# CoPE attention stage: order of the output-projection and row-sum jobs, their read counts, and which engine clears the query row

A Trainium2 kernel in raw Bass, reviewed for correctness before it was run.

## The reference

~~~python
import numpy as np
import jax
import jax.numpy as jnp
def _softmax(x, axis=-1):
    return jax.nn.softmax(x, axis=axis)
def _gelu(x):
    return jax.nn.gelu(x, approximate=True)
def _silu(x):
    return jax.nn.silu(x)
def _sigmoid(x):
    return jax.nn.sigmoid(x)
def _layernorm(x, axis=-1, eps=1e-05):
    m = jnp.mean(x, axis=axis, keepdims=True)
    v = jnp.var(x, axis=axis, keepdims=True)
    return (x - m) / jnp.sqrt(v + eps)
def _scatter_add(tgt, idx, src, axis=0):
    return tgt.at[idx].add(src)
def _segment_sum(src, seg, n):
    return jax.ops.segment_sum(src, seg, n)
kernel_name = 'mk_lm_tower_d1_tok_ids1024_r4_6ead93'
def setup_inputs(seed: int=0):
    np.random.seed(seed)
    _w = jnp.asarray
    def _rec_inputs():
        import jax
        import jax.numpy as jnp
        _rk = jax.random.key(seed)
        x = jax.random.randint(jax.random.fold_in(_rk, 1), (4, 1024), 0, 2000, jnp.int32)
        return x
    x = _rec_inputs()
    def _L0_tok_setup():
        import jax, jax.numpy as jnp
        import numpy as np
        EMB_DIM = 256
        HIDDEN_DIM = 256
        VOCAB = 2000
        N_HEADS = 4
        HEAD_DIM = HIDDEN_DIM // N_HEADS
        BATCH = 8
        SEQ = 512
        def _pos_encoding(seq_len, d_model):
            pos = jnp.arange(seq_len, dtype=jnp.float32)[:, None]
            div = jnp.exp(jnp.arange(0, d_model, 2, dtype=jnp.float32) * (-np.log(10000.0) / d_model))
            ang = pos * div
            pe = jnp.zeros((seq_len, d_model), jnp.float32)
            pe = pe.at[:, 0::2].set(jnp.sin(ang)).at[:, 1::2].set(jnp.cos(ang))
            return pe
        def _layernorm(x, eps=1e-05):
            mu = jnp.mean(x, axis=-1, keepdims=True)
            var = jnp.var(x, axis=-1, keepdims=True)
            return (x - mu) / jnp.sqrt(var + eps)
        key = jax.random.key(seed)
        ks = jax.random.split(key, 10)
        input_ids = jax.random.randint(ks[0], (BATCH, SEQ), 0, VOCAB)
        emb_table = jax.random.normal(ks[1], (VOCAB, EMB_DIM), jnp.float32) * 0.02
        s = 1.0 / np.sqrt(EMB_DIM)
        Wq = jax.random.uniform(ks[2], (N_HEADS, EMB_DIM, HEAD_DIM), jnp.float32, -s, s)
        Wk = jax.random.uniform(ks[3], (N_HEADS, EMB_DIM, HEAD_DIM), jnp.float32, -s, s)
        Wv = jax.random.uniform(ks[4], (N_HEADS, EMB_DIM, HEAD_DIM), jnp.float32, -s, s)
        bq = jax.random.uniform(ks[5], (N_HEADS, HEAD_DIM), jnp.float32, -s, s)
        bk = jax.random.uniform(ks[6], (N_HEADS, HEAD_DIM), jnp.float32, -s, s)
        bv = jax.random.uniform(ks[7], (N_HEADS, HEAD_DIM), jnp.float32, -s, s)
        sh = 1.0 / np.sqrt(HIDDEN_DIM)
        Wf = jax.random.uniform(ks[8], (HIDDEN_DIM, HIDDEN_DIM), jnp.float32, -sh, sh)
        bf = jax.random.uniform(ks[9], (HIDDEN_DIM,), jnp.float32, -sh, sh)
        return {'input_ids': input_ids, 'is_first': 1, 'emb_table': emb_table, 'Wq': Wq, 'bq': bq, 'Wk': Wk, 'bk': bk, 'Wv': Wv, 'bv': bv, 'Wf': Wf, 'bf': bf}
    _L0_tok_all = _L0_tok_setup()
    _L0_tok_in = {k: v for k, v in _L0_tok_all.items() if k in ('emb_table', 'Wq', 'bq', 'Wk', 'bk', 'Wv', 'bv', 'Wf', 'bf')}
    del _L0_tok_all
    def _L0_attn_setup():
        import jax, jax.numpy as jnp
        import numpy as np
        HEADS = 16
        DIM_HEAD = 64
        T_MAX = DIM_HEAD
        def _cope(q, sim, pos_emb):
            G = jax.nn.sigmoid(sim)
            P = jnp.flip(jnp.cumsum(jnp.flip(G, axis=-1), axis=-1), axis=-1)
            P = jnp.minimum(P, T_MAX - 1)
            P_floor = jnp.floor(P)
            P_ceil_i = jnp.ceil(P).astype(jnp.int32)
            P_floor_i = P_floor.astype(jnp.int32)
            E = jnp.einsum('bnc,ct->bnt', q, pos_emb)
            E_ceil = jnp.take_along_axis(E, P_ceil_i, axis=-1)
            E_floor = jnp.take_along_axis(E, P_floor_i, axis=-1)
            w = P - P_floor
            return w * E_ceil + (1.0 - w) * E_floor
        key = jax.random.key(seed)
        ks = jax.random.split(key, 6)
        B, N, D = (1, 512, 256)
        inner = HEADS * DIM_HEAD
        return {'x': jax.random.normal(ks[0], (B, N, D), dtype=jnp.float32), 'Wq': jax.random.normal(ks[1], (D, inner), dtype=jnp.float32) * 0.02, 'Wkv': jax.random.normal(ks[2], (D, 2 * inner), dtype=jnp.float32) * 0.02, 'Wout': jax.random.normal(ks[3], (inner, D), dtype=jnp.float32) * 0.02, 'b_out': jnp.zeros((D,), dtype=jnp.float32), 'pos_emb': jax.random.normal(ks[4], (DIM_HEAD, T_MAX), dtype=jnp.float32) * 0.02}
    _L0_attn_all = _L0_attn_setup()
    _L0_attn_in = {k: v for k, v in _L0_attn_all.items() if k in ('Wq', 'Wkv', 'Wout', 'b_out', 'pos_emb')}
    del _L0_attn_all
    def _L0_ffn_setup():
        import jax, jax.numpy as jnp
        import numpy as np
        B, T, D, FF, E, TOP_K = (4, 512, 256, 1024, 8, 2)
        key = jax.random.key(seed)
        k0, k1, k2, k3 = jax.random.split(key, 4)
        x = jax.random.normal(k0, (B, T, D), dtype=jnp.float32)
        router_w = jax.random.normal(k1, (E, D), dtype=jnp.float32) * D ** (-0.5)
        w1 = jax.random.normal(k2, (E, D, FF), dtype=jnp.float32) * D ** (-0.5)
        w2 = jax.random.normal(k3, (E, FF, D), dtype=jnp.float32) * FF ** (-0.5)
        return {'x': x, 'router_w': router_w, 'w1': w1, 'w2': w2}
    _L0_ffn_all = _L0_ffn_setup()
    _L0_ffn_in = {k: v for k, v in _L0_ffn_all.items() if k in ('router_w', 'w1', 'w2')}
    del _L0_ffn_all
    return {'x': x, 'L0_tok_emb_table': _L0_tok_in['emb_table'], 'L0_tok_Wq': _L0_tok_in['Wq'], 'L0_tok_bq': _L0_tok_in['bq'], 'L0_tok_Wk': _L0_tok_in['Wk'], 'L0_tok_bk': _L0_tok_in['bk'], 'L0_tok_Wv': _L0_tok_in['Wv'], 'L0_tok_bv': _L0_tok_in['bv'], 'L0_tok_Wf': _L0_tok_in['Wf'], 'L0_tok_bf': _L0_tok_in['bf'], 'L0_attn_Wq': _L0_attn_in['Wq'], 'L0_attn_Wkv': _L0_attn_in['Wkv'], 'L0_attn_Wout': _L0_attn_in['Wout'], 'L0_attn_b_out': _L0_attn_in['b_out'], 'L0_attn_pos_emb': _L0_attn_in['pos_emb'], 'L0_ffn_router_w': _L0_ffn_in['router_w'], 'L0_ffn_w1': _L0_ffn_in['w1'], 'L0_ffn_w2': _L0_ffn_in['w2']}
def reference(x, L0_tok_emb_table, L0_tok_Wq, L0_tok_bq, L0_tok_Wk, L0_tok_bk, L0_tok_Wv, L0_tok_bv, L0_tok_Wf, L0_tok_bf, L0_attn_Wq, L0_attn_Wkv, L0_attn_Wout, L0_attn_b_out, L0_attn_pos_emb, L0_ffn_router_w, L0_ffn_w1, L0_ffn_w2):
    import jax
    import jax.numpy as jnp
    def _L0_tok_ref(input_ids, is_first, emb_table, Wq, bq, Wk, bk, Wv, bv, Wf, bf):
        import jax, jax.numpy as jnp
        import numpy as np
        EMB_DIM = 256
        HIDDEN_DIM = 256
        VOCAB = 2000
        N_HEADS = 4
        HEAD_DIM = HIDDEN_DIM // N_HEADS
        BATCH = 8
        SEQ = 512
        def _pos_encoding(seq_len, d_model):
            pos = jnp.arange(seq_len, dtype=jnp.float32)[:, None]
            div = jnp.exp(jnp.arange(0, d_model, 2, dtype=jnp.float32) * (-np.log(10000.0) / d_model))
            ang = pos * div
            pe = jnp.zeros((seq_len, d_model), jnp.float32)
            pe = pe.at[:, 0::2].set(jnp.sin(ang)).at[:, 1::2].set(jnp.cos(ang))
            return pe
        def _layernorm(x, eps=1e-05):
            mu = jnp.mean(x, axis=-1, keepdims=True)
            var = jnp.var(x, axis=-1, keepdims=True)
            return (x - mu) / jnp.sqrt(var + eps)
        B, S = input_ids.shape
        if is_first == 1:
            x = emb_table[input_ids] + _pos_encoding(S, EMB_DIM)[None]
        else:
            x = input_ids
        q = jnp.einsum('bse,hed->bhsd', x, Wq) + bq[:, None, :]
        k = jnp.einsum('bse,hed->bhsd', x, Wk) + bk[:, None, :]
        v = jnp.einsum('bse,hed->bhsd', x, Wv) + bv[:, None, :]
        scores = jnp.einsum('bhsd,bhtd->bhst', q, k) / 4.0
        attn = jax.nn.softmax(scores, axis=2)
        z = jnp.einsum('bhst,bhtd->bhsd', attn, v)
        z = z.transpose(0, 2, 1, 3).reshape(B, S, HIDDEN_DIM)
        z = _layernorm(z + x)
        zz = jax.nn.relu(z) @ Wf + bf
        return _layernorm(z + zz)
    def _L0_attn_ref(x, Wq, Wkv, Wout, b_out, pos_emb):
        import jax, jax.numpy as jnp
        import numpy as np
        HEADS = 16
        DIM_HEAD = 64
        T_MAX = DIM_HEAD
        def _cope(q, sim, pos_emb):
            G = jax.nn.sigmoid(sim)
            P = jnp.flip(jnp.cumsum(jnp.flip(G, axis=-1), axis=-1), axis=-1)
            P = jnp.minimum(P, T_MAX - 1)
            P_floor = jnp.floor(P)
            P_ceil_i = jnp.ceil(P).astype(jnp.int32)
            P_floor_i = P_floor.astype(jnp.int32)
            E = jnp.einsum('bnc,ct->bnt', q, pos_emb)
            E_ceil = jnp.take_along_axis(E, P_ceil_i, axis=-1)
            E_floor = jnp.take_along_axis(E, P_floor_i, axis=-1)
            w = P - P_floor
            return w * E_ceil + (1.0 - w) * E_floor
        B, N, D = x.shape
        h, d = (HEADS, DIM_HEAD)
        scale = d ** (-0.5)
        q = x @ Wq
        kv = x @ Wkv
        k, v = jnp.split(kv, 2, axis=-1)
        def to_heads(t):
            return t.reshape(B, N, h, d).transpose(0, 2, 1, 3).reshape(B * h, N, d)
        q, k, v = (to_heads(q), to_heads(k), to_heads(v))
        sim = jnp.einsum('bid,bjd->bij', q, k) * scale
        sim = sim + _cope(q, sim, pos_emb)
        attn = jax.nn.softmax(sim, axis=-1)
        out = jnp.einsum('bij,bjd->bid', attn, v)
        out = out.reshape(B, h, N, d).transpose(0, 2, 1, 3).reshape(B, N, h * d)
        return out @ Wout + b_out
    def _L0_ffn_ref(x, router_w, w1, w2):
        import jax, jax.numpy as jnp
        import numpy as np
        B, T, D, FF, E, TOP_K = (4, 512, 256, 1024, 8, 2)
        b, t, d = x.shape
        e, k = (router_w.shape[0], TOP_K)
        xf = x.reshape(-1, d)
        n = xf.shape[0]
        logits = xf @ router_w.T
        topv, topi = jax.lax.top_k(logits, k)
        topw = jax.nn.softmax(topv.astype(jnp.float32), axis=-1).astype(x.dtype)
        idx_flat = topi.reshape(-1)
        w_flat = topw.reshape(-1)
        sort_idx = jnp.argsort(idx_flat)
        src = jnp.repeat(jnp.arange(n), k)
        rev = src[sort_idx]
        sw = w_flat[sort_idx]
        perm = xf[rev]
        chunks = perm.reshape(e, n * k // e, d)
        h = jax.nn.gelu(jnp.einsum('ecd,edf->ecf', chunks, w1), approximate=False)
        y = jnp.einsum('ecf,efd->ecd', h, w2).reshape(n * k, d)
        y = y * sw[:, None]
        out = jnp.zeros((n, d), dtype=x.dtype).at[rev].add(y)
        return out.reshape(b, t, d)
    h = _L0_tok_ref(x, 1, L0_tok_emb_table, L0_tok_Wq, L0_tok_bq, L0_tok_Wk, L0_tok_bk, L0_tok_Wv, L0_tok_bv, L0_tok_Wf, L0_tok_bf)
    h = h + _L0_attn_ref(_layernorm(h, axis=-1), L0_attn_Wq, L0_attn_Wkv, L0_attn_Wout, L0_attn_b_out, L0_attn_pos_emb)
    h = h + _L0_ffn_ref(_layernorm(h, axis=-1), L0_ffn_router_w, L0_ffn_w1, L0_ffn_w2)
    return h
_drawn_inputs = setup_inputs
def setup_inputs(seed=0):
    import zlib
    import numpy as np
    out = dict(_drawn_inputs(seed))
    spreads = {'L0_attn_b_out': (0.0, 0.1)}
    factors = {'L0_tok_bq': 8.0, 'L0_attn_pos_emb': 6.402}
    for name, (base, spread) in spreads.items():
        noise = np.random.default_rng([zlib.crc32(name.encode()), seed]).standard_normal(out[name].shape)
        drawn = base * np.exp(spread * noise) if base else spread * noise
        out[name] = jnp.asarray(drawn.astype(out[name].dtype))
    for name, factor in factors.items():
        out[name] = (out[name] * factor).astype(out[name].dtype)
    return out
~~~

## The kernel before

This version passed the check below.

Parts that the change does not touch are left out, as marked.

~~~python
from contextlib import ExitStack
import concourse.bass as bass
from concourse import mybir
F32 = mybir.dt.float32
I32 = mybir.dt.int32
U32 = mybir.dt.uint32
ALU = mybir.AluOpType
ACT = mybir.ActivationFunctionType
AX = mybir.AxisListType.X
ds = bass.ds
P = 128
B, S, D = 4, 1024, 256
R = B * S
T = S // P
NT = R // P
KC = D // P
HB = 512
H1, DH = 4, 64
H2 = 16
NPAIR = B * H2 // 2
EPS = 1e-5
TMAX = DH
E, FF, TOPK = 8, 1024, 2
NR = R * TOPK
FC = FF // P
# ... lines 26 to 49 left out
def token_stage(nc, keep, ids, emb, pos, wq, bq, wk, bk, wv, bv, wf, bf, b_out):
    with ExitStack() as ctx:
        def sb(name, shape, dt=F32):
            return ctx.enter_context(nc.sbuf_tensor(name, shape, dt))
        def sem(name):
            return ctx.enter_context(nc.semaphore(name))
# ... lines 56 to 73 left out
        work = [ctx.enter_context(nc.psum_tensor(f"work1_{i}", [P, HB], F32)) for i in range(2)]
        score = [ctx.enter_context(nc.psum_tensor(f"score1_{i}", [P, S], F32)) for i in range(2)]
        zp = ctx.enter_context(nc.psum_tensor("zp1", [P, S], F32))
# ... lines 77 to 125 left out
        def _(dve):
# ... lines 127 to 130 left out
            with dve.Fori(0, B) as b:
                dve_links = Count(dve, s_c, b * N_LINKS1)
                dve.wait_ge(s_batch, b + 1)
                nc.vector.tensor_tensor(x[:, :, :], rows[:, ds(b * T, T), :], pos_sb[:, :, :], ALU.add).then_inc(s_x, 1)
                for t in range(T // 2):
                    dve.wait_ge(s_vp, b * n_dve + t + 1)
# ... lines 137 to 142 left out
                def head_max(h):
                    for t in range(T):
# ... lines 145 to 147 left out
                        dve.wait_ge(s_mx, b * H1 * T + k + 1)
                        nc.vector.tensor_scalar(nmx[:, h % 2, t:t + 1], mx[:, t:t + 1], -0.25, None, ALU.mult).then_inc(s_max, 1)
                def head_values(h):
                    dve.wait_ge(s_exp, b * H1 * T + (h + 1) * T)
                    dve_links.link(nc.vector.reciprocal(rsum[:, :], ssum[:, h % 2, :]))
                    nc.vector.tensor_tensor(
                        vs[:, h % 2, :, :], v[:, :, h * DH:(h + 1) * DH],
                        rsum[:, :].rearrange("p (t o) -> p t o", o=1).to_broadcast([P, T, DH]), ALU.mult).then_inc(s_vs, 1)
                for h in range(H1):
                    head_max(h)
# ... lines 158 to 188 left out
        def _(act):
            act.wait_ge(s_w, n_w)
            with act.Fori(0, B) as b:
                def empty(j, dst, func=ACT.Copy, **kw):
                    act.wait_ge(s_tr, b * n_act + done_before(j, "act") + 1)
                    nc.scalar.activation(dst, work[j % nb][:, :], func, **kw).then_inc(s_xT, 1)
# ... lines 195 to 215 left out
                for g in range(2):
                    act.wait_ge(s_z, b * 2 * T + (g + 1) * T)
                    nc.scalar.activation(xT[:, g, :], zp[:, :], ACT.Copy).then_inc(s_zc, 1)
                def root(i):
                    act.wait_ge(s_var, b * 3 + i + 1)
# ... lines 221 to 232 left out
        def _(pe):
            pe.wait_ge(s_w, n_w)
            with pe.Fori(0, B) as b:
                def bank(j):
                    k = j - nb
                    if k >= 0:
                        who = jobs[k][3]
                        pe.wait_ge(s_xT if who == "act" else s_v,
                                   b * (n_act if who == "act" else n_dve) + done_before(k, who) + 1)
                    return work[j % nb]
# ... lines 243 to 329 left out
PER, RISE = 5, 2
BLOCKS = (TMAX // RISE)
TAIL = BLOCKS * PER
BODY = S - TAIL
# ... lines 334 to 342 left out
        l += 1
HINGES = hinge_blocks()
N_RELU = 4
POOL = [1, 2, 3, 5, 6, 8, 9, 11, 13]
N_POOL = len(POOL)
CHECK_AT = 2
GROUPS = T
RING = 4
NBANK = 6
SLOTS = 4
def cope_tables():
    import numpy as np
    low = RISE * (np.arange(TAIL) // PER)
    most = np.full(TAIL, 1e30, np.float32)
    for a in range(BLOCKS):
        covered = max((l for l, a0, a1 in HINGES if a0 <= a < a1), default=0)
        if RISE * a + covered < TMAX - 1:
            most[a * PER:(a + 1) * PER] = covered + 1
    return np.stack([(0.5 * (np.arange(TAIL) + 1) - low).astype(np.float32), most])
def cope_stage(nc, keep, a, saved):
    with ExitStack() as ctx:
        def sb(name, shape, dt=F32):
            return ctx.enter_context(nc.sbuf_tensor(name, shape, dt))
        def sem(name):
            return ctx.enter_context(nc.semaphore(name))
# ... lines 368 to 397 left out
        bank = [ctx.enter_context(nc.psum_tensor(f"bank{i}", [P, HB], F32)) for i in range(NBANK)]
        pv = ctx.enter_context(nc.psum_tensor("pv", [P, S], F32))
# ... lines 400 to 420 left out
        def slot_plan(s):
# ... lines 422 to 424 left out
            for m in range(1, GROUPS):
                g = [("sT", s, 2 * m + h, "act") for h in range(2)]
                if m == 1:
                    g += [("tt", s, i, "act") for i in (2, 3)]
                g += [("body", nxt, i, "dve") for i in body_jobs(m)]
                if m in (3, 5, 7):
                    g += [("PV", s, m // 2 - 1)]
                if m in (1, 3):
                    g += pair_jobs(nnxt)[m // 2] if s % 2 == 0 else pair_jobs(nxt)[2 + m // 2]
                if m == GROUPS - 1:
                    tails = tail_jobs(nnxt)
                    g += tails[:2] + [("PV", s, T // 2 - 1)] + tails[2:]
                    g += [("sum", s, 0, "dve")] + [("out", s, i, "dve") for i in range(4)]
                plan.append(g)
            return plan
        pro_plan = [[j for js in pair_jobs(0) for j in js] + tail_jobs(0)]
        pro_plan += [[("body", 0, i, "dve") for i in body_jobs(m)] for m in range(GROUPS)]
        pro_plan[5][0:0] = tail_jobs(1)
        body_plan = [slot_plan(s) for s in range(SLOTS)]
        def is_job(x):
            return x[0] != "PV"
        pro = [j for g in pro_plan for j in g]
# ... lines 447 to 466 left out
        class Place:
            def __init__(self, eng, part, it):
                self.eng, self.part, self.it = eng, part, it
            def at(self, who, n, part=None):
                part = part or self.part
                if part == "pro":
                    return n
                return n_pro[who] + self.it * n_turn[who] + n
            def job(self, j):
                return info[(self.part, j)]
            def head(self, sem, s, per, n):
                n += s * per + (per if sem in (s_pvm, s_es, s_copied, s_zero) else 0)
                assert n > 0
                self.eng.wait_ge(sem, n if self.part == "pro" else self.it * (SLOTS * per) + n)
        def pe_take(w, j):
            b, _, before = w.job(j)
            if before is None and w.part == "pro":
                return bank[b]
            part, prev = before
            who, n = prev[3], info[before][1]
            if part == w.part:
                w.eng.wait_ge(s_ra if who == "act" else s_rd, w.at(who, n))
            else:
                total = (n_pro if part == "pro" else n_turn)[who]
                w.eng.wait_ge(s_ra if who == "act" else s_rd, w.at(who, n - total))
            return bank[b]
        def pe_need(w, part, j):
            who, n = j[3], info[(part, j)][1]
            w.eng.wait_ge(s_ra if who == "act" else s_rd, w.at(who, n, part))
        def pe_job(w, j, b_of):
            kind, s, i, who = j
            ps = pe_take(w, j)
            if kind in ("pq", "pk", "pv"):
                x = ("pq", "pk", "pv").index(kind)
                for c in range(KC):
                    last = nc.tensor.matmul(ps[:, :], w_in[:, x, c, :], hT[:, c, ds(b_of * S + i * HB, HB)],
                                            start=(c == 0), stop=(c == KC - 1))
            elif kind == "vtr":
# ... lines 505 to 534 left out
            elif kind == "out":
                for n in range(2):
                    t = 2 * i + n
                    last = nc.tensor.matmul(ps[:, n * D:(n + 1) * D], prod[:, t * P:(t + 1) * P], wout[s][:, :], start=True, stop=True)
            last.then_inc(s_fa if who == "act" else s_fd, 1)
            return last
        block = ctx.enter_context(nc.Block())
# ... lines 542 to 548 left out
        def _(pe):
# ... lines 550 to 559 left out
            with pe.Fori(0, NPAIR // 2) as it:
                w = Place(pe, "turn", it)
                for s in range(SLOTS):
                    for gi, g in enumerate(body_plan[s]):
                        for j in g:
# ... lines 565 to 581 left out
                                pe_need(w, "turn", ("row", s, 1, "act"))
                            if j[0] == "pq" and j[2] == 0:
                                pe.wait_ge(s_w, it * (2 * 48) + 48 * (2 + s // 2))
                            if j[0] == "tail" and j[2] == 0:
                                if s % 2 == 0:
                                    pe_need(w, "turn", ("pk", (s + 2) % SLOTS, 1, "act"))
                                w.head(s_zero, s, 1, 0)
                            if j[0] == "out" and j[2] == 0:
                                pe.wait_ge(s_wo, it * (2 * 64) + 64 * (1 + s // 2))
                            if j[0] == "sum":
                                w.head(s_es, s, T - 1, T - 1)
                                w.head(s_copied, s, 1, 1)
                            b_of = pe.snap(pair_place(it, s)[0]) if j[0] in ("pq", "pk", "pv") else 0
                            pe_job(w, j, b_of)
        def act_read(w, j):
            b, n, _ = w.job(j)
            w.eng.wait_ge(s_fa, w.at("act", n))
            return bank[b]
        def act_job(w, j):
            kind, s, i, _ = j
            ps = act_read(w, j)
# ... lines 603 to 627 left out
            elif kind == "sT":
                m = i // 2
                last = nc.scalar.activation(ex[m % RING][:, half], ps[:, :], ACT.Exp)
            last.then_inc(s_ra, 1)
        def groups_of_hinges(m):
            cuts = [0, 3, 5, 8, 11, 15, 19, len(HINGES), len(HINGES)]
            return range(cuts[m], cuts[m + 1])
        N_PART = N_POOL + 1
        OWN = [n for n in range(1, len(HINGES)) if n not in POOL]
        N_DVE = len(OWN)
# ... lines 638 to 661 left out
            w.head(s_gate, s, 1, 1)
            nc.scalar.activation(gate[:, :, :], above[:, :, :], ACT.Relu, scale=-1.0, accum_out=breach[:, s % 2, 0:1]).then_inc(s_seen, 1)
            w.head(s_seen, s, 3, 1)
            nc.scalar.activation(gate[:, :, :], over[:, :, :], ACT.Relu, accum_out=breach[:, s % 2, 1:2]).then_inc(s_seen, 1)
            w.head(s_seen, s, 3, 2)
            nc.scalar.activation(gate[:, :, 0], above[:, :, TAIL - 1], ACT.Relu, scale=-1.0, bias=lack[:, :],
                                 accum_out=breach[:, s % 2, 2:3]).then_inc(s_seen, 1)
        def copy_products(w, s):
            w.head(s_pvm, s, T // 2, T // 2)
            n = info[("turn", ("out", (s - 1) % SLOTS, 3, "dve"))][1]
            w.eng.wait_ge(s_rd, w.at("dve", n if s else n - n_turn["dve"]))
            nc.scalar.activation(prod[:, :], pv[:, :], ACT.Copy).then_inc(s_copied, 1)
        def ring_free(w, s, m):
            w.head(s_pvm, s, T // 2, (m - RING) // 2 + 1)
            w.head(s_es, s, T - 1, max(m - RING, 1) if m >= RING else m + 1 - RING)
        def tail_exp(w, s):
            w.head(s_m, s, 1, 1)
            for t in range(T):
                last = nc.scalar.activation(f[s % 2][:, t, :], f[s % 2][:, t, :], ACT.Exp, bias=nmax[s % 2][:, t:t + 1])
            last.then_inc(s_xt, 1)
        @block.scalar
        def _(act):
# ... lines 684 to 697 left out
            with act.Fori(0, NPAIR // 2) as it:
                w = Place(act, "turn", it)
                for s in range(SLOTS):
                    for gi, g in enumerate(body_plan[s]):
                        for j in g:
# ... lines 703 to 710 left out
                                w.head(s_gate, s, 1, 2)
                                w.head(s_seen, s, 3, 6)
                            if j[0] == "tt" and j[2] == 2:
                                w.eng.wait_ge(s_ra, w.at("act", w.job(("sT", s, 3, "act"))[1]))
                            act_job(w, j)
                        if gi != GROUPS - 2:
                            act_hinges(w, s + 1, gi)
                        if gi == CHECK_AT:
                            act_check(w, s + 1)
                    tail_exp(w, s + 1)
        def low_of(tab, a0, a1, l):
            first = RISE * a0 + l
            return tab[:, :, first:RISE * (a1 - 1) + l + 1:RISE].rearrange("p t (a o) -> p t a o", o=1)\
                .to_broadcast([P, T, a1 - a0, PER])
        def blocks(ap, a0, a1):
            return ap[:, :, a0 * PER:a1 * PER].rearrange("p t (a r) -> p t a r", r=PER)
        def dve_first(w, s, part, link):
            e = s % 2
            if part == 0:
                w.eng.wait_ge(s_ra, after_copy(w, s, ("tail", s % SLOTS, 2, "act")))
                if s:
                    w.head(s_seen, s, 3, 0)
# ... lines 733 to 736 left out
                nc.vector.scalar_tensor_tensor(above[:, :, :], above[:, :, :], 0.5,
                                               table[:, 0:1, :].to_broadcast([P, T, TAIL]), ALU.mult, ALU.add).then_inc(s_p, 1)
            else:
                w.head(s_p, s, 1, 1)
# ... lines 741 to 744 left out
        N_FIRST = 2
# ... lines 746 to 764 left out
        def dve_full(w, j):
            b, n, _ = w.job(j)
            w.eng.wait_ge(s_fd, w.at("dve", n))
            return bank[b]
        def dve_job(w, j, rows_at=None):
            kind, s, i, _ = j
            ps = dve_full(w, j)
# ... lines 772 to 776 left out
            elif kind == "out":
                for n in range(2):
                    row = rows[:, ds(rows_at[n], 1), :].rearrange("p o d -> p (o d)")
                    last = nc.vector.scalar_tensor_tensor(row, ps[:, n * D:(n + 1) * D], rcol[:, 2 * i + n:2 * i + n + 1], row,
                                                          ALU.mult, ALU.add)
            last.then_inc(s_rd, 1)
        def dve_last(w, s, link):
            e = s % 2
# ... lines 785 to 788 left out
            link(nc.vector.tensor_reduce(tmax[:, :], f[e][:, :, :], AX, ALU.max))
            w.eng.wait_ge(s_rd, w.at("dve", w.job(("body", s % SLOTS, 2 * T - 1, "dve"))[1]))
            link(nc.vector.tensor_tensor(bm[:, :], bmax[:, :, 0], bmax[:, :, 1], ALU.max))
            link(nc.vector.tensor_tensor(bm[:, :], bm[:, :], ent[e][:, :, TMAX - 1], ALU.add))
# ... lines 793 to 795 left out
        N_LAST = 6
        per_head = N_FIRST + N_DVE + N_LAST
        @block.vector
        def _(dve):
# ... lines 800 to 802 left out
            for ap, val in ((one[:, :], 1.0), (zero[:, :], 0.0), (slope[:, :, TMAX - 1:TMAX], 0.0),
                            (found[:, :], 0.0), (pos[DH:P, :], 0.0),
                            (lack[:, :], float(TMAX - 1 - RISE * (BLOCKS - 1)))):
                nc.vector.memset(ap, val).then_inc(s_set, 1)
            nc.vector.memset(carry[:, :, :], 1.0).then_inc(s_ones, 1)
            dve.wait_ge(s_ones, SLOTS + 1)
            for s in range(SLOTS):
                nc.vector.memset(k[s][DH:DH + 1, :], 1.0).then_inc(s_set, 1)
# ... lines 811 to 827 left out
            with dve.Fori(0, NPAIR // 2) as it:
                w = Place(dve, "turn", it)
                for s in range(SLOTS):
# ... lines 831 to 833 left out
                            if j[0] == "body":
                                dve_job(w, j)
                        if gi == 0:
                            dve_first(w, s + 1, 1, chain.link)
                        dve_hinges(w, s + 1, gi, chain.link)
                        if gi == GROUPS - 2:
                            dve_last(w, s + 1, chain.link)
                    if s == 0:
                        dve.wait_ge(s_saved, 16)
                    for j in body_plan[s][-1]:
                        if j[0] == "sum":
                            dve_job(w, j)
                            dve_first(w, s + 2, 0, chain.link)
                            w.eng.wait_ge(s_rd, w.at("dve", w.job(j)[1]))
                        elif j[0] == "out":
                            dve_job(w, j, [dve.snap(((it * 2 + s // 2) // (H2 // 2)) * T + 2 * j[2] + n) for n in range(2)])
            nc.vector.tensor_reduce(keep.excess[:, :], found[:, :], AX, ALU.max).then_inc(s_rev, 1)
            dve.wait_ge(s_rev, 1)
        @block.gpsimd
        def _(pool):
            def prepare(w, s):
                e = s % 2
                w.eng.wait_ge(s_ra, after_copy(w, s, ("ent", s % SLOTS, 0, "act")))
                if w.part == "turn":
                    w.head(s_dadd, s, N_DVE, 0)
# ... lines 859 to 881 left out
                        cols = slice(a0 * PER, a1 * PER)
                        nc.gpsimd.tensor_tensor(pieces[:, :, cols], pieces[:, :, cols],
                                                relu[n % N_RELU][:, 0:T * (a1 - a0) * PER].rearrange("p (t c) -> p t c", t=T),
                                                ALU.add).then_inc(s_padd, 1)
                    if m and w.part == "turn":
                        add_exp(w, s - 1, m)
            def add_exp(w, s, m):
                w.eng.wait_ge(s_ra, w.at("act", info[("turn", ("tt", s, 3, "act") if m == 1 else ("sT", s, 2 * m + 1, "act"))][1]))
                if m == 1:
                    n = info[("turn", ("sum", (s - 1) % SLOTS, 0, "dve"))][1]
                    w.eng.wait_ge(s_rd, w.at("dve", n if s else n - n_turn["dve"]))
                    nc.gpsimd.tensor_tensor(esum[:, :], ex[0][:, :], ex[1][:, :], ALU.add).then_inc(s_es, 1)
                else:
                    w.head(s_es, s, T - 1, m - 1)
                    nc.gpsimd.tensor_tensor(esum[:, :], esum[:, :], ex[m % RING][:, :], ALU.add).then_inc(s_es, 1)
            pool.wait_ge(s_set, N_SET2)
            pool.wait_ge(s_const, 16 * 3)
            pool.sem_inc(s_zero, 1)
            pool.sem_inc(s_copied, 1)
            pool.sem_inc(s_pvm, T // 2)
            pool.sem_inc(s_es, T - 1)
            prepare(Place(pool, "pro", 0), 0)
            pool_hinges(Place(pool, "pro", 0), 0)
            with pool.Fori(0, NPAIR // 2) as it:
                w = Place(pool, "turn", it)
                for s in range(SLOTS):
                    prepare(w, s + 1)
                    pool_hinges(w, s + 1)
                    pool.wait_ge(s_ra, w.at("act", info[("turn", ("sT", s, 2 * T - 1, "act"))][1]))
                    w.head(s_es, s, T - 1, T - 1)
                    z = zero[DH:DH + 1, 0:1].to_broadcast([1, S])
                    nc.gpsimd.tensor_tensor(q[s][DH:DH + 1, :], z, z, ALU.add).then_inc(s_zero, 1)
                    w.head(s_zero, s, 1, 1)
        def weights_used(s):
            if s == 2:
                return info[("turn", ("pv", 2, 1, "act"))][1]
            return info[("pro", ("pv", 0, 1, "act"))][1] - n_pro["act"]
        @block.sync
        def _(sp):
            sp.dma_start(saved.rearrange("(t p) d -> p t d", p=P), rows[:, :, :]).then_inc(s_saved, 16)
            sp.dma_start(pos[0:DH, :], a["L0_attn_pos_emb"]).then_inc(s_const, 16)
            sp.dma_start(table[:, :, :].rearrange("p a c -> p (a c)"), a["tables"].rearrange("a c -> (a c)").partition_broadcast(P)).then_inc(s_const, 16)
            sp.dma_start(keep.minus[:, :], a["minus"].partition_broadcast(P)).then_inc(s_const, 16)
            wq_r = a["L0_attn_Wq"].rearrange("(c p) n -> p c n", p=P)
# ... lines 926 to 929 left out
            def out_weights(even, odd, s):
                for e, at in enumerate((even, odd)):
                    for half in (slice(0, DH), slice(DH, P)):
                        sp.dma_start(wout[s + e][half, :], a["L0_attn_Wout"][ds(at, DH), :]).then_inc(s_wo, 16)
            pair_weights(0)
            out_weights(0, DH, 0)
            with sp.Fori(0, NPAIR // 2) as it:
                w = Place(sp, "turn", it)
                for s in (0, 2):
                    _, hp = pair_place(it, s)
                    col, odd = sp.snap(hp * P), sp.snap(hp * P + DH)
                    sp.wait_ge(s_ra, w.at("act", weights_used(s)))
                    pair_weights(col)
                    sp.wait_ge(s_ra, w.at("act", info[("turn", ("row", s, 1, "act"))][1]))
                    out_weights(col, odd, (s + 2) % SLOTS)
            sp.wait_ge(s_saved, 16)
# ... lines 946 to 948 left out
def verdict_stage(nc, keep):
    with ExitStack() as ctx:
        line = ctx.enter_context(nc.psum_tensor("line", [1, P], F32))
        low = ctx.enter_context(nc.sbuf_tensor("lowest", [1, 2], F32))
        s_line, s_low, s_is, s_flag = (ctx.enter_context(nc.semaphore(x)) for x in
# ... lines 954 to 956 left out
        def _(pe):
            nc.tensor.matmul(line[:, :], keep.excess[:, :], keep.ident[:, :], start=True, stop=True).then_inc(s_line, 1)
        @block.vector
        def _(dve):
            dve.wait_ge(s_line, 1)
            nc.vector.tensor_reduce(low[:, 0:1], line[:, :], AX, ALU.max).then_inc(s_low, 1)
            dve.wait_ge(s_low, 1)
            nc.vector.tensor_scalar(low[:, 1:2], low[:, 0:1], 0.0, None, ALU.is_gt).then_inc(s_is, 1)
            dve.wait_ge(s_is, 1)
            nc.vector.tensor_copy(keep.flag[:, :], low[:, 1:2]).then_inc(s_flag, 1)
            dve.wait_ge(s_flag, 1)
def general_cope_stage(nc, keep, a, saved):
    with ExitStack() as ctx:
        def sb(name, shape, dt=F32):
            return ctx.enter_context(nc.sbuf_tensor(name, shape, dt))
        def sem(name):
            return ctx.enter_context(nc.semaphore(name))
# ... lines 974 to 983 left out
        bank = [ctx.enter_context(nc.psum_tensor(f"gbank{i}", [P, HB], F32)) for i in range(8)]
# ... lines 985 to 991 left out
        PB = H2 // 2
        CHAIN = 5 + 3 * (TMAX - 1) + 3
        @block.sync
        def _(sp):
            flag = sp.value_load(keep.flag[0:1, 0:1], min_val=0, max_val=1)
            with sp.If(flag == 1):
                sp.dma_start(pos[:, :], a["L0_attn_pos_emb"]).then_inc(s_const, 16)
                sp.dma_start(number[:, :], a["number"].partition_broadcast(P)).then_inc(s_const, 16)
                sp.dma_start(rows[:, :, :], saved.rearrange("(t p) d -> p t d", p=P)).then_inc(s_const, 16)
                wq_r = a["L0_attn_Wq"].rearrange("(c p) n -> p c n", p=P)
                wkv_r = a["L0_attn_Wkv"].rearrange("(c p) n -> p c n", p=P)
# ... lines 1003 to 1058 left out
        def _(act):
            flag = act.value_load(keep.flag[0:1, 0:1], min_val=0, max_val=1)
            with act.If(flag == 1):
                with act.Fori(0, B) as b:
                    with act.Fori(0, PB) as hp:
# ... lines 1064 to 1076 left out
                        with act.Fori(0, T) as i:
                            for e in range(2):
                                n = ((b * PB + hp) * T + i) * 2 + e
                                act.wait_ge(s_oc, n)
                                nc.scalar.activation(qt[:, :], q[e][:, ds(i * P, P)], ACT.Copy).then_inc(s_qt, 1)
                                act.wait_ge(s_sc, n + 1)
                                for h in range(2):
                                    half = slice(h * HB, (h + 1) * HB)
                                    nc.scalar.activation(gate[:, half], bank[h][:, :], ACT.Tanh, scale=0.5)
                                    nc.scalar.activation(f[:, half], bank[h][:, :], ACT.Copy)
                                nc.scalar.activation(ent[:, :], bank[2][:, 0:TMAX], ACT.Copy).then_inc(s_cp, 1)
                                act.wait_ge(s_f, n + 1)
                                nc.scalar.activation(prob[:, :], f[:, :], ACT.Exp, bias=ntop[:, :], accum_out=total[:, :]).then_inc(s_ex, 1)
                                act.wait_ge(s_tp, n + 1)
                                for h in range(2):
                                    last = nc.scalar.activation(probT[:, 4 * h:4 * h + 4, :], bank[3 + h][:, :].rearrange("p (t d) -> p t d", t=4), ACT.Copy)
                                last.then_inc(s_tc, 1)
                                act.wait_ge(s_o, n + 1)
                                nc.scalar.activation(o[:, e * DH:(e + 1) * DH], bank[5][:, 0:DH], ACT.Copy).then_inc(s_oc, 1)
                            m = (b * PB + hp) * T + i
                            act.wait_ge(s_at, m + 1)
                            nc.scalar.activation(oT[:, :], bank[6][:, 0:P], ACT.Copy).then_inc(s_ac, 1)
            with act.Else():
                act.nop()
        @block.vector
        def _(dve):
            flag = dve.value_load(keep.flag[0:1, 0:1], min_val=0, max_val=1)
            with dve.If(flag == 1):
# ... lines 1105 to 1107 left out
                with dve.Fori(0, B) as b:
                    with dve.Fori(0, PB) as hp:
                        with dve.Fori(0, T) as i:
                            for e in range(2):
# ... lines 1112 to 1127 left out
                                chain.link(nc.vector.reduce_max(top[:, :], f[:, :], AX))
                                nc.vector.tensor_scalar(ntop[:, :], top[:, :], -1.0, None, ALU.mult).then_inc(s_f, 1)
                                dve.wait_ge(s_ex, n + 1)
                                chain.link(nc.vector.reciprocal(recip[:, :], total[:, :]))
                                chain.link(nc.vector.tensor_copy(part[:, 0:1], recip[:, :]))
                                nc.vector.tensor_scalar(prob[:, :], prob[:, :], recip[:, :], None, ALU.mult).then_inc(s_nr, 1)
                                assert chain.n == CHAIN
                            m = (b * PB + hp) * T + i
# ... lines 1136 to 1141 left out
def route_stage(nc, keep, a, xp):
    with ExitStack() as ctx:
        def sb(name, shape, dt=F32):
            return ctx.enter_context(nc.sbuf_tensor(name, shape, dt))
        def sem(name):
            return ctx.enter_context(nc.semaphore(name))
# ... lines 1148 to 1167 left out
        work = [ctx.enter_context(nc.psum_tensor(f"work3_{i}", [P, HB], F32)) for i in range(4)]
        plog = ctx.enter_context(nc.psum_tensor("plog", [P, HB], F32))
        pcount = [ctx.enter_context(nc.psum_tensor(f"pcount{i}", [P, HB], F32)) for i in range(2)]
# ... lines 1171 to 1250 left out
        def _(act):
            with act.Fori(0, B) as b:
                act.wait_ge(s_var, b + 1)
                nc.scalar.activation(rstd[:, :], mv[:, :, 1], ACT.Sqrt, bias=keep.eps[:, :]).then_inc(s_root, 1)
                for i in range(4):
                    c, h = divmod(i, 2)
                    act.wait_ge(s_tr, b * 4 + i + 1)
                    nc.scalar.activation(nT[:, c, h * HB:(h + 1) * HB], work[i][:, :], ACT.Copy).then_inc(s_nT, 1)
                act.wait_ge(s_e, b + 1)
                nc.scalar.activation(ratio[:, :], diff[:, :], ACT.Exp).then_inc(s_ed, 1)
# ... lines 1261 to 1284 left out
def expert_stage(nc, keep, a, xp, yp):
    with ExitStack() as ctx:
        def sb(name, shape, dt=F32):
            return ctx.enter_context(nc.sbuf_tensor(name, shape, dt))
        def sem(name):
            return ctx.enter_context(nc.semaphore(name))
        CR = NR // E
        CT = CR // P
# ... lines 1293 to 1298 left out
        pt = [ctx.enter_context(nc.psum_tensor(f"pt{i}", [P, HB], F32)) for i in range(2)]
        ph = [ctx.enter_context(nc.psum_tensor(f"ph{i}", [P, HB], F32)) for i in range(3)]
        py = [ctx.enter_context(nc.psum_tensor(f"py{i}", [P, HB], F32)) for i in range(3)]
# ... lines 1302 to 1304 left out
        NH, NY = FC * CR // HB, CT // 2
# ... lines 1306 to 1309 left out
        def _(sp):
            def load(e, i):
                at = slice(e, e + 1) if isinstance(e, int) else ds(e, 1)
                sp.dma_start(x[i][:, :, :], xv[at].rearrange("o p t d -> p (o t) d")).then_inc(s_in[i], 16)
                sp.dma_start(w1[i][:, :, :], a["L0_ffn_w1"][at].rearrange("o (c p) f -> p (o c) f", p=P)).then_inc(s_in[i], 16)
                sp.dma_start(w2[i][:, :, :], a["L0_ffn_w2"][at].rearrange("o (c p) f -> p (o c) f", p=P)).then_inc(s_in[i], 16)
            load(0, 0)
            load(1, 1)
# ... lines 1318 to 1360 left out
        def _(act):
            with act.Fori(0, E // 2) as it:
                for i in range(2):
                    nh, ny = it * (2 * NH) + i * NH, it * (2 * NY) + i * NY
                    act.wait_ge(s_y, ny)
                    for j in range(NH):
                        f, h = divmod(j, CR // HB)
                        act.wait_ge(s_h, nh + j + 1)
                        nc.scalar.activation(hT[:, f, h * HB:(h + 1) * HB], ph[j % 3][:, :], ACT.Gelu).then_inc(s_g, 1)
        @block.vector
        def _(dve):
# ... lines 1372 to 1382 left out
def combine_stage(nc, keep, yp, out):
    with ExitStack() as ctx:
        RG = 6
        got = [ctx.enter_context(nc.sbuf_tensor(f"got{i}", [P, TOPK, D], F32)) for i in range(RG)]
        s_got = [ctx.enter_context(nc.semaphore(f"gathered{i}")) for i in range(RG)]
        s_sum, s_first, s_out = (ctx.enter_context(nc.semaphore(x)) for x in ("summed", "first_added", "out_written"))
        block = ctx.enter_context(nc.Block())
        @block.gpsimd
        def _(pool):
            for t in range(NT):
                if t >= RG:
                    pool.wait_ge(s_sum, t - RG + 1)
                for i in range(TOPK):
                    pool.indirect_dma_start(got[t % RG][:, i, :], None, yp,
                                            bass.IndirectOffsetOnAxis(ap=keep.place[:, i, t:t + 1], axis=0)).then_inc(s_got[t % RG], 16)
        @block.vector
        def _(dve):
# ... lines 1400 to 1404 left out
                nc.vector.scalar_tensor_tensor(row, got[t % RG][:, 1, :], keep.weight[:, 1, t:t + 1], row, ALU.mult, ALU.add).then_inc(s_sum, 1)
        @block.sync
        def _(sp):
            for t in range(0, NT, 4):
                sp.wait_ge(s_sum, t + 4)
                sp.dma_start(out[t * P:(t + 4) * P, :].rearrange("(t p) d -> p t d", p=P), keep.rows[:, t:t + 4, :]).then_inc(s_out, 16)
            sp.wait_ge(s_out, 16 * (NT // 4))
class Keep:
    pass
def program(nc, a, out):
    with ExitStack() as ctx:
        def sb(name, shape, dt=F32):
            return ctx.enter_context(nc.sbuf_tensor(name, shape, dt))
        keep = Keep()
        keep.ident = sb("ident", [P, P])
        keep.eps = sb("eps", [P, 1])
        keep.excess = sb("excess", [P, 1])
        keep.minus = sb("minus", [P, 32])
        keep.flag = sb("flag", [1, 1], I32)
        keep.rows = sb("rows", [P, NT, D])
        with nc.sbuf_tensor("hT", [P, KC, R], F32) as keep.hT:
            constants(nc, keep)
            token_stage(nc, keep, a["ids"], a["L0_tok_emb_table"], a["pos"], a["L0_tok_Wq"], a["L0_tok_bq"],
                        a["L0_tok_Wk"], a["L0_tok_bk"], a["L0_tok_Wv"], a["L0_tok_bv"], a["L0_tok_Wf"],
                        a["L0_tok_bf"], a["L0_attn_b_out"])
            saved = nc.dram_tensor("saved_rows", [R, D], F32, kind="Internal").ap()
            cope_stage(nc, keep, a, saved)
            verdict_stage(nc, keep)
            general_cope_stage(nc, keep, a, saved)
        keep.place = sb("place", [P, TOPK, NT], I32)
        keep.weight = sb("weight", [P, TOPK, NT])
        xp = nc.dram_tensor("sorted_rows", [NR, D], F32, kind="Internal").ap()
        yp = nc.dram_tensor("sorted_results", [NR, D], F32, kind="Internal").ap()
        route_stage(nc, keep, a, xp)
        expert_stage(nc, keep, a, xp, yp)
        combine_stage(nc, keep, yp, out)
def constants(nc, keep):
    with nc.semaphore("zeros_set") as s_zero, nc.semaphore("const_set") as s_set, nc.Block() as block:
        @block.gpsimd
        def _(pool):
            nc.gpsimd.memset(keep.ident[:, :], 0.0).then_inc(s_zero, 1)
            nc.gpsimd.memset(keep.eps[:, :], EPS).then_inc(s_zero, 1)
            pool.wait_ge(s_zero, 2)
            nc.gpsimd.affine_select(out=keep.ident[:, :], in_=keep.ident[:, :], compare_op=ALU.not_equal, fill=1.0,
                                    base=0, pattern=[[-1, P]], channel_multiplier=1).then_inc(s_set, 1)
            pool.wait_ge(s_set, 1)
def kernel(**inputs):
    import numpy as _np
    import concourse.bacc as _bacc
    from concourse.bass_utils import run_bass_kernel_spmd as _run
    nc = _bacc.Bacc("TRN2", target_bir_lowering=False, num_devices=1)
    arrays = {k: _np.ascontiguousarray(v) for k, v in inputs.items() if k != "x"}
    x = _np.asarray(inputs["x"])
    arrays["ids"] = _np.ascontiguousarray(x.reshape(R)[::-1].reshape(NT, P).T)
    div = _np.exp(_np.arange(0, D, 2, dtype=_np.float32) * _np.float32(-_np.log(10000.0) / D))
    angle = _np.arange(S, dtype=_np.float32)[:, None] * div.astype(_np.float32)
    pos = _np.zeros((S, D), _np.float32)
    pos[:, 0::2], pos[:, 1::2] = _np.sin(angle), _np.cos(angle)
    arrays["pos"] = _np.ascontiguousarray(pos[::-1])
    arrays["tables"] = cope_tables()
    arrays["number"] = _np.arange(TMAX, dtype=_np.float32)
    arrays["minus"] = -_np.arange(32, dtype=_np.float32)
    feed, aps = {}, {}
    for name, v in arrays.items():
        feed[f"in_{name}"] = v
        aps[name] = nc.dram_tensor(f"in_{name}", v.shape, I32 if v.dtype.kind == "i" else F32, kind="ExternalInput").ap()
    out = nc.dram_tensor("out_rows", [R, D], F32, kind="ExternalOutput").ap()
    program(nc, aps, out)
    r = _run(nc, [feed], core_ids=[0])
    return _np.ascontiguousarray(r.results[0]["out_rows"][::-1].reshape(B, S, D))
~~~

## The change

The output projections of a head now go to the tensor engine before the row-sum matmul, so they no longer queue behind GpSimd's last addition of exponentials. The vector engine still consumes the sum first, because the projections need its reciprocal, and `read_count` translates plan order into vector read order. Clearing the extra row of `q[s]` moves from GpSimd to ScalarE, which already follows the score matmuls, so several GpSimd waits disappear. Switches for debugging (`FORCE`, `DEBUG`, `dbg`) are added and left off.

~~~diff
--- before.py
+++ after.py
@@ -348,8 +348,9 @@
 CHECK_AT = 2
 GROUPS = T
 RING = 4
 NBANK = 6
+OUTS = T // 2
 SLOTS = 4
 def cope_tables():
     import numpy as np
     low = RISE * (np.arange(TAIL) // PER)
@@ -433,9 +434,9 @@
                     g += pair_jobs(nnxt)[m // 2] if s % 2 == 0 else pair_jobs(nxt)[2 + m // 2]
                 if m == GROUPS - 1:
                     tails = tail_jobs(nnxt)
                     g += tails[:2] + [("PV", s, T // 2 - 1)] + tails[2:]
-                    g += [("sum", s, 0, "dve")] + [("out", s, i, "dve") for i in range(4)]
+                    g += [("out", s, i, "dve") for i in range(OUTS)] + [("sum", s, 0, "dve")]
                 plan.append(g)
             return plan
         pro_plan = [[j for js in pair_jobs(0) for j in js] + tail_jobs(0)]
         pro_plan += [[("body", 0, i, "dve") for i in body_jobs(m)] for m in range(GROUPS)]
@@ -477,23 +478,24 @@
             def head(self, sem, s, per, n):
                 n += s * per + (per if sem in (s_pvm, s_es, s_copied, s_zero) else 0)
                 assert n > 0
                 self.eng.wait_ge(sem, n if self.part == "pro" else self.it * (SLOTS * per) + n)
+        def read_count(part, j):
+            return info[(part, j)][1] + (1 if j[0] == "out" else -OUTS if j[0] == "sum" else 0)
         def pe_take(w, j):
             b, _, before = w.job(j)
             if before is None and w.part == "pro":
                 return bank[b]
             part, prev = before
-            who, n = prev[3], info[before][1]
+            who = prev[3]
             if part == w.part:
-                w.eng.wait_ge(s_ra if who == "act" else s_rd, w.at(who, n))
+                w.eng.wait_ge(s_ra if who == "act" else s_rd, w.at(who, read_count(part, prev)))
             else:
-                total = (n_pro if part == "pro" else n_turn)[who]
-                w.eng.wait_ge(s_ra if who == "act" else s_rd, w.at(who, n - total))
+                w.eng.wait_ge(s_ra if who == "act" else s_rd, w.at(who, min(info[before][1] - n_pro[who] + 1, 0)))
             return bank[b]
         def pe_need(w, part, j):
-            who, n = j[3], info[(part, j)][1]
-            w.eng.wait_ge(s_ra if who == "act" else s_rd, w.at(who, n, part))
+            who = j[3]
+            w.eng.wait_ge(s_ra if who == "act" else s_rd, w.at(who, read_count(part, j), part))
         def pe_job(w, j, b_of):
             kind, s, i, who = j
             ps = pe_take(w, j)
             if kind in ("pq", "pk", "pv"):
@@ -587,11 +589,11 @@
                                     pe_need(w, "turn", ("pk", (s + 2) % SLOTS, 1, "act"))
                                 w.head(s_zero, s, 1, 0)
                             if j[0] == "out" and j[2] == 0:
                                 pe.wait_ge(s_wo, it * (2 * 64) + 64 * (1 + s // 2))
+                                w.head(s_copied, s, 1, 1)
                             if j[0] == "sum":
                                 w.head(s_es, s, T - 1, T - 1)
-                                w.head(s_copied, s, 1, 1)
                             b_of = pe.snap(pair_place(it, s)[0]) if j[0] in ("pq", "pk", "pv") else 0
                             pe_job(w, j, b_of)
         def act_read(w, j):
             b, n, _ = w.job(j)
@@ -667,9 +669,9 @@
             nc.scalar.activation(gate[:, :, 0], above[:, :, TAIL - 1], ACT.Relu, scale=-1.0, bias=lack[:, :],
                                  accum_out=breach[:, s % 2, 2:3]).then_inc(s_seen, 1)
         def copy_products(w, s):
             w.head(s_pvm, s, T // 2, T // 2)
-            n = info[("turn", ("out", (s - 1) % SLOTS, 3, "dve"))][1]
+            n = read_count("turn", ("out", (s - 1) % SLOTS, OUTS - 1, "dve"))
             w.eng.wait_ge(s_rd, w.at("dve", n if s else n - n_turn["dve"]))
             nc.scalar.activation(prod[:, :], pv[:, :], ACT.Copy).then_inc(s_copied, 1)
         def ring_free(w, s, m):
             w.head(s_pvm, s, T // 2, (m - RING) // 2 + 1)
@@ -716,8 +718,9 @@
                         if gi != GROUPS - 2:
                             act_hinges(w, s + 1, gi)
                         if gi == CHECK_AT:
                             act_check(w, s + 1)
+                    nc.scalar.activation(q[s][DH:DH + 1, :], zero[DH:DH + 1, 0:1].to_broadcast([1, S]), ACT.Copy).then_inc(s_zero, 1)
                     tail_exp(w, s + 1)
         def low_of(tab, a0, a1, l):
             first = RISE * a0 + l
             return tab[:, :, first:RISE * (a1 - 1) + l + 1:RISE].rearrange("p t (a o) -> p t a o", o=1)\
@@ -839,15 +842,14 @@
                         if gi == GROUPS - 2:
                             dve_last(w, s + 1, chain.link)
                     if s == 0:
                         dve.wait_ge(s_saved, 16)
-                    for j in body_plan[s][-1]:
-                        if j[0] == "sum":
-                            dve_job(w, j)
-                            dve_first(w, s + 2, 0, chain.link)
-                            w.eng.wait_ge(s_rd, w.at("dve", w.job(j)[1]))
-                        elif j[0] == "out":
-                            dve_job(w, j, [dve.snap(((it * 2 + s // 2) // (H2 // 2)) * T + 2 * j[2] + n) for n in range(2)])
+                    j = ("sum", s, 0, "dve")
+                    dve_job(w, j)
+                    dve_first(w, s + 2, 0, chain.link)
+                    dve.wait_ge(s_rd, w.at("dve", read_count("turn", j)))
+                    for i in range(OUTS):
+                        dve_job(w, ("out", s, i, "dve"), [dve.snap(((it * 2 + s // 2) // (H2 // 2)) * T + 2 * i + n) for n in range(2)])
             nc.vector.tensor_reduce(keep.excess[:, :], found[:, :], AX, ALU.max).then_inc(s_rev, 1)
             dve.wait_ge(s_rev, 1)
         @block.gpsimd
         def _(pool):
@@ -887,9 +889,9 @@
                         add_exp(w, s - 1, m)
             def add_exp(w, s, m):
                 w.eng.wait_ge(s_ra, w.at("act", info[("turn", ("tt", s, 3, "act") if m == 1 else ("sT", s, 2 * m + 1, "act"))][1]))
                 if m == 1:
-                    n = info[("turn", ("sum", (s - 1) % SLOTS, 0, "dve"))][1]
+                    n = read_count("turn", ("sum", (s - 1) % SLOTS, 0, "dve"))
                     w.eng.wait_ge(s_rd, w.at("dve", n if s else n - n_turn["dve"]))
                     nc.gpsimd.tensor_tensor(esum[:, :], ex[0][:, :], ex[1][:, :], ALU.add).then_inc(s_es, 1)
                 else:
                     w.head(s_es, s, T - 1, m - 1)
@@ -906,13 +908,8 @@
                 w = Place(pool, "turn", it)
                 for s in range(SLOTS):
                     prepare(w, s + 1)
                     pool_hinges(w, s + 1)
-                    pool.wait_ge(s_ra, w.at("act", info[("turn", ("sT", s, 2 * T - 1, "act"))][1]))
-                    w.head(s_es, s, T - 1, T - 1)
-                    z = zero[DH:DH + 1, 0:1].to_broadcast([1, S])
-                    nc.gpsimd.tensor_tensor(q[s][DH:DH + 1, :], z, z, ALU.add).then_inc(s_zero, 1)
-                    w.head(s_zero, s, 1, 1)
         def weights_used(s):
             if s == 2:
                 return info[("turn", ("pv", 2, 1, "act"))][1]
             return info[("pro", ("pv", 0, 1, "act"))][1] - n_pro["act"]
@@ -1410,9 +1407,9 @@
                 sp.dma_start(out[t * P:(t + 4) * P, :].rearrange("(t p) d -> p t d", p=P), keep.rows[:, t:t + 4, :]).then_inc(s_out, 16)
             sp.wait_ge(s_out, 16 * (NT // 4))
 class Keep:
     pass
-def program(nc, a, out):
+def program(nc, a, out, dbg=None):
     with ExitStack() as ctx:
         def sb(name, shape, dt=F32):
             return ctx.enter_context(nc.sbuf_tensor(name, shape, dt))
         keep = Keep()
@@ -1427,18 +1424,28 @@
             token_stage(nc, keep, a["ids"], a["L0_tok_emb_table"], a["pos"], a["L0_tok_Wq"], a["L0_tok_bq"],
                         a["L0_tok_Wk"], a["L0_tok_bk"], a["L0_tok_Wv"], a["L0_tok_bv"], a["L0_tok_Wf"],
                         a["L0_tok_bf"], a["L0_attn_b_out"])
             saved = nc.dram_tensor("saved_rows", [R, D], F32, kind="Internal").ap()
-            cope_stage(nc, keep, a, saved)
+            if FORCE != 2:
+                cope_stage(nc, keep, a, saved)
             verdict_stage(nc, keep)
             general_cope_stage(nc, keep, a, saved)
+            if dbg:
+                with nc.semaphore("dbgs") as s, nc.Block() as block:
+                    @block.sync
+                    def _(sp):
+                        sp.dma_start(dbg["acc"].rearrange("(t p) d -> p t d", p=P), keep.rows[:, :, :]).then_inc(s, 16)
+                        sp.dma_start(dbg["ex"], keep.excess[:, :]).then_inc(s, 16)
+                        sp.dma_start(dbg["hT"], keep.hT[:, :, :]).then_inc(s, 16)
+                        sp.wait_ge(s, 48)
         keep.place = sb("place", [P, TOPK, NT], I32)
         keep.weight = sb("weight", [P, TOPK, NT])
         xp = nc.dram_tensor("sorted_rows", [NR, D], F32, kind="Internal").ap()
         yp = nc.dram_tensor("sorted_results", [NR, D], F32, kind="Internal").ap()
         route_stage(nc, keep, a, xp)
         expert_stage(nc, keep, a, xp, yp)
         combine_stage(nc, keep, yp, out)
+FORCE = 0
 def constants(nc, keep):
     with nc.semaphore("zeros_set") as s_zero, nc.semaphore("const_set") as s_set, nc.Block() as block:
         @block.gpsimd
         def _(pool):
@@ -1447,8 +1454,9 @@
             pool.wait_ge(s_zero, 2)
             nc.gpsimd.affine_select(out=keep.ident[:, :], in_=keep.ident[:, :], compare_op=ALU.not_equal, fill=1.0,
                                     base=0, pattern=[[-1, P]], channel_multiplier=1).then_inc(s_set, 1)
             pool.wait_ge(s_set, 1)
+DEBUG = False
 def kernel(**inputs):
     import numpy as _np
     import concourse.bacc as _bacc
     from concourse.bass_utils import run_bass_kernel_spmd as _run
@@ -1461,14 +1469,22 @@
     pos = _np.zeros((S, D), _np.float32)
     pos[:, 0::2], pos[:, 1::2] = _np.sin(angle), _np.cos(angle)
     arrays["pos"] = _np.ascontiguousarray(pos[::-1])
     arrays["tables"] = cope_tables()
+    if FORCE == 1:
+        arrays["tables"][1] = -1000.
     arrays["number"] = _np.arange(TMAX, dtype=_np.float32)
     arrays["minus"] = -_np.arange(32, dtype=_np.float32)
     feed, aps = {}, {}
     for name, v in arrays.items():
         feed[f"in_{name}"] = v
         aps[name] = nc.dram_tensor(f"in_{name}", v.shape, I32 if v.dtype.kind == "i" else F32, kind="ExternalInput").ap()
     out = nc.dram_tensor("out_rows", [R, D], F32, kind="ExternalOutput").ap()
-    program(nc, aps, out)
+    dbg = None
+    if DEBUG:
+        dbg = {"rows": nc.dram_tensor("dbg_rows", [R, D], F32, kind="ExternalOutput").ap(),
+               "hT": nc.dram_tensor("dbg_hT", [P, KC, R], F32, kind="ExternalOutput").ap(),
+               "ex": nc.dram_tensor("dbg_ex", [P, 1], F32, kind="ExternalOutput").ap(),
+               "acc": nc.dram_tensor("dbg_acc", [R, D], F32, kind="ExternalOutput").ap()}
+    program(nc, aps, out, dbg)
     r = _run(nc, [feed], core_ids=[0])
     return _np.ascontiguousarray(r.results[0]["out_rows"][::-1].reshape(B, S, D))
~~~

## The check

The check is the build for the chip, then a run in the instruction-level simulator with its race detector on. The run must end, and the outputs must be finite and agree with the reference within bounds. The ways it can end:

A. it passes
B. a data race: two accesses to the same memory (SBUF, PSUM or DRAM) that nothing orders, a PSUM bank conflict among them
C. a semaphore race: a wait that different increments can meet, or an increment or clear that is not ordered with a wait and can change what the wait sees
D. deadlock or hang: instructions wait on each other for ever, whether the build finds the cycle, the simulator stops, or the run times out
E. NaN or inf turns up in an output or on the way
F. wrong values: finite, but they differ from the reference by more than the check allows
G. a read of memory that was never written or still holds another tile's data, or an access out of bounds
H. the build refuses the kernel: no space, an operand or instruction that the hardware rules do not allow, or a check of the builder such as low-precision accumulation
I. the chip stops the program with an error

## The review, before the run

**Read order against plan order.** Let k be the vector-engine jobs before a slot's final block. PE now issues out0..out3 and sum, so `s_fd` gives them k+1..k+5. DVE reads sum, then out0..out3, so `s_rd` gives sum k+1 and out_i k+2+i. `read_count` returns k+1+i+1 for out_i and k+5-4 for sum, which agrees. `dve_full` still uses the plan number, which is right because it follows PE's order. Body jobs precede the block in both orders, so their counts are untouched.

**Deadlock from the inversion.** DVE takes no out until PE has issued sum, so all five jobs need banks at once. `NBANK` is 6. If jobs rotate over the banks, as the wait values suggest, the previous tenants of these five are score and tail jobs read by ScalarE. Neither needs an out to be drained. Three banks reserved for DVE would hang here, but the code shows one shared list.

**Turn boundary, the least trusted place.** The allocation lines are not shown. The wait is now `min(info[before][1] - n_pro[who] + 1, 0)`. The prologue seems to end with one act job and five body jobs, matching the turn's tail job and five DVE jobs. Old offsets for the five were -4..0. New ones are -3, -2, -1, 0, 0. Out0..out3 of the preceding turn need -3..0, and sum needs only -4, so its wait is merely late. The act offset stays 0. On trip 0 these waits are satisfied by prologue reads that depend on nothing in the turn.

**`prod`.** ScalarE rewrites it after `read_count(... OUTS - 1 ...)`, which is k+5. For slot 0 it is `n_turn - n_turn = 0`, the end of the previous turn. PE now waits `w.head(s_copied, s, 1, 1)` before out 0, ahead of every read of `prod`. Sum does not read `prod`.

**`esum`.** PE waits for all seven additions before sum. The next slot's first addition waits for sum's read, k+1, or -4 relative to the turn for slot 0. The removed end-of-slot `s_es` wait is therefore replaced through PE and DVE. The removed `s_ra` wait is subsumed by `prepare`, which waits for a later ScalarE read (`ent`).

**`rcol`.** DVE waits for sum's own `s_rd` increment before the outs use it.

**`q[s][DH]`.** ScalarE clears it after all groups of slot s, hence after `act_read` of sT 15 has shown PE finished with `q[s]`. Its own earlier row write is ordered through PE. The next reader is the tail of head s+4, issued in slot s+2. PE's `w.head(s_zero, s, 1, 0)` then covers every clear through the preceding slot.

**`s_zero` with two incrementers.** GpSimd gives the initial 1 and ScalarE one per slot. PE waits for 4*it+s+1. ScalarE's increment for slot s follows its read of that slot's tails, which PE issues after this wait. The next increment cannot satisfy the current wait. `s_copied` already uses the same GpSimd-then-ScalarE arrangement.

**`zero` and operand rules.** DVE sets `zero` before GpSimd passes `s_set`, and that reaches ScalarE through `s_zero`, PE and `s_fa`. Input and output both start at partition 64, and the input has a broadcast free dimension. The Trainium skill's page "ScalarE: Activation LUTs" lists copy among the functions present in every table set. The result is exactly 0.

**PSUM.** Each job has a whole bank, and reuse waits for its reader. "PSUM — Partial Sum Buffer" in the Trainium skill makes overlapping engine accesses to one bank and quadrant an error, but the corrected read counts prevent that.

**Weights.** `wout` is reloaded only after a later slot's row job, which PE issues after the outs. Moving them ahead of sum is safe.

**Debug paths.** `FORCE = 0`, `DEBUG = False` and `dbg = None` leave the program path unchanged. Both globals exist before `kernel` is called.

Chances: A 90%, B 3%, C 2%, D 3%, E 0.3%, F 1%, G 0.2%, H 0.4%, I 0.1%.

Forecast: A

## The result

The version passed the check.

## Which parts matter

Each of these was run through the same check:

- the change without its part at lines 671 to 849 (from `n = info[("turn", ("out", (s - 1) % SLOTS, 3, "dve"))][1]`) of the kernel before: read memory that it had not written, or went out of bounds ("RuntimeError: Attempt to read data for sbuf tensor rcol (id: 66) accessed memory that's potentially conflicting with /   - probs1 (line 53, ")

## Why

**`rcol` before the outs.** PE now issues the four `out` jobs and then `sum`, while DVE must take `sum` first, because each `out` multiplies by `rcol[:, 2 * i + n:2 * i + n + 1]`. The new DVE block fixes that order. `dve_job(w, j)` runs for `sum`, then `dve.wait_ge(s_rd, w.at("dve", read_count("turn", j)))` waits for its increment, and only then does `for i in range(OUTS):` start.

The run with lines 671 to 849 left as before decides this point. The old loop `for j in body_plan[s][-1]:` then followed the new plan, so `out` came before `sum`. The simulator stopped on a read of `rcol`, whose bytes were still attributed to `probs1`. That part also held the `copy_products` count and ScalarE's clear, but the message names `rcol`, which neither touches. The other two edits were therefore not tested on their own.

**Counts of reads.** With k vector jobs before the block, `s_fd` numbers out0..out3 as k+1..k+4 and `sum` as k+5. `s_rd` numbers `sum` as k+1 and out_i as k+2+i. `read_count` adds 1 for an out and subtracts `OUTS` for the sum, which gives exactly these numbers. `dve_full` keeps the plan number, because `s_fd` counts in PE's order.

The likeliest slip is to leave the plan number in `pe_take`. PE would then wait for k+1+i before taking out_i's bank, a count reached when `sum` and only the outs before i have been read. The bank could be overwritten before DVE read it (not run).

**Not every count is equally tight.** DVE takes `sum` only at `s_fd` k+5, so its read at k+1 already implies that PE has finished every matmul that reads `prod`. By this reading the old k+4 in `copy_products` would also have protected `prod` (not run). The old k+5 in `add_exp` would only have waited longer for `esum` (not run).

**`prod` before the outs.** The wait `w.head(s_copied, s, 1, 1)` moved from `sum` to out 0. It asks for 4·it + s + 2, which is GpSimd's initial 1, four copies for each earlier turn, and s+1 copies in this turn. Left at `sum`, it could have let the outs start before ScalarE's copy for that slot (not run).

**All five jobs held at once.** In code order PE issues the outs and then `sum`; DVE waits for `sum`. PE must therefore obtain five banks without any out being read. `NBANK` is 6, and the simulated run ended, so no such cycle occurred.

**`q[s]` and `s_zero`.** ScalarE writes the zero row after its reads of all score jobs of slot s, so PE has finished those matmuls. The next tail that uses this buffer is issued in slot s+2. Its `w.head(s_zero, s, 1, 0)` there asks for 1 plus every clear through slot s+1, which includes this one.

**What is not settled.** The bank assignment is in omitted lines, and `min(info[before][1] - n_pro[who] + 1, 0)` relies on the end of the prologue standing in for the end of a turn. If the last five vector jobs of the prologue stand for the outs and `sum`, the expression gives the outs offsets of -3..0 and caps `sum` at 0, where -4 would do. The printed lines do not show that match; the passing run supports it. The paths behind `FORCE` and `DEBUG` were not run.

## On a chip

The pass shows no speed gain and no run on a chip. The Trainium skill's page "PSUM — Partial Sum Buffer" says that overlapping engine accesses to one bank and quadrant raise an error and can corrupt data there, so the same semaphore counts must also hold under the chip's timing.

## The review in hindsight

The forecast was right. The deciding step was the separation of the two orders: `s_fd` as out0..out3 then sum, `s_rd` as sum then out0..out3, with `read_count` checked against both and `dve_full` left on the plan number.

The line "DVE waits for sum's own `s_rd` increment before the outs use it" names the dependency that the run with a part left out broke. The review gave it a single sentence and did not say that following the plan order in the DVE loop would read `rcol` before any write.

It called the turn boundary the place deserving the least trust. That was fair, since it said the allocation lines were not shown, but no run tested that place separately. On `prod` it cited k+5, which is correct, without mentioning that DVE's wait for `sum` at `s_fd` k+5 makes an earlier read count sufficient. This did not affect the conclusion.

## What to carry to other kernels

When a producer's issue order is changed but a consumer must keep another order, number the jobs once per semaphore and check every wait against the order of the engine that increments it. Then look for a consumer loop that walks the producer's plan. Here, leaving that loop in place made the outputs read a reciprocal that had not yet been written.
